# A change to a kernel

A Trainium2 kernel in raw Bass. Each change is traced through the code before it is run; then its result is given, and at the end why.

## The inputs

The reference program's inputs, by name, type and shape:

~~~text
L0_attn_target: float32 [1, 2048, 128]
L0_attn_w_qkv: float32 [128, 384]
L0_attn_w_proj: float32 [128, 128]
L0_attn_b_proj: float32 [128]
L0_attn_ln_gamma: float32 [128]
L0_attn_ln_beta: float32 [128]
L0_ffn_cn_w1: float32 [128, 128]
L0_ffn_cn_b1: float32 [128]
L0_ffn_cn_w2: float32 [128, 64]
L0_ffn_cn_b2: float32 [64]
L0_ffn_cn_w3: float32 [64, 32]
L0_ffn_cn_b3: float32 [32]
L0_ffn_cn_w4: float32 [32, 1]
L0_ffn_cn_b4: float32 [1]
L0_ffn_gc_w1: float32 [128, 64]
L0_ffn_gc_b1: float32 [64]
L0_ffn_gc_w2: float32 [64, 32]
L0_ffn_gc_b2: float32 [32]
L0_ffn_gc_w3: float32 [32, 1]
L0_ffn_gc_b3: float32 [1]
L0_ffn_adaptive_range: float32 [1]
L1_attn_w_qkv: float32 [128, 384]
L1_attn_b_qkv: float32 [384]
L1_attn_a_q: float32 [8, 16]
L1_attn_b_q: float32 [16, 8]
L1_attn_a_v: float32 [8, 16]
L1_attn_b_v: float32 [16, 8]
L1_attn_w_proj: float32 [128, 128]
L1_attn_b_proj: float32 [128]
L1_ffn_router: float32 [128, 8]
L1_ffn_experts_gate: float32 [8, 128, 64]
L1_ffn_experts_up: float32 [8, 128, 64]
L1_ffn_experts_down: float32 [8, 64, 128]
L1_ffn_shared_gate: float32 [128, 128]
L1_ffn_shared_up: float32 [128, 128]
L1_ffn_shared_down: float32 [128, 128]
~~~

## The kernel

This version passes the check below. Parts that the changes do not touch are left out, as marked.

~~~python
import itertools
import math
import numpy as np
import concourse.bass as bass
from concourse import mybir
from contextlib import ExitStack
fp32 = mybir.dt.float32
bf16 = mybir.dt.bfloat16
fp32r = mybir.dt.float32r
ALU = mybir.AluOpType
ACT = mybir.ActivationFunctionType
AX = mybir.AxisListType
P = 128
N = 2048
CW = 512
NC = N // CW
TW = 128
NT = N // TW
TPC = CW // TW
# ... lines 20 to 44 left out
def tile(t, i):
    return t[:, i * TW:(i + 1) * TW]
class Names:
    def __init__(self, nc, stack, prefix):
        self.nc, self.stack, self.prefix = nc, stack, prefix
    def sem(self, name):
        return self.stack.enter_context(self.nc.semaphore(f"{self.prefix}_{name}"))
    def sb(self, name, shape, dt):
        return self.stack.enter_context(self.nc.sbuf_tensor(f"{self.prefix}_{name}", shape, dt))
    def dram(self, name, shape, dt):
        return self.nc.dram_tensor(f"{self.prefix}_{name}", shape, dt, kind="Internal").ap()
class Constants:
    EARLY = ("cn_w1", "cn_w2", "cn_w3", "cn_w4", "gc_w1", "gc_w2", "gc_w3", "cn_b1", "cn_b2", "cn_b3", "cn_b4",
             "gc_b1", "gc_b2", "gc_b3", "arange")
    LORA = ("aqT", "bq", "avT", "bv", "wqT1", "wvT1", "bq1", "bv1", "wproj1", "bproj1")
    LATE = ("wqkv0", "wproj0", "bproj0", "gamma", "beta", "wqkv1", "bk1", "router", "s_gate", "s_up", "s_down")
    def __init__(self, nc, n, dram, k):
        self.nc, self.dram, self.k = nc, dram, k
        for name in self.EARLY + self.LORA + self.LATE:
            if name not in ("aqT", "avT"):
                k[name] = n.sb(name, list(dram[name].shape), fp32)
        for b, name in enumerate(("aqT", "avT")):
            k[name] = k["sums"][:, b, :].rearrange("p (u r) -> p u r", u=2)
        k["e_parts"] = n.sb("e_parts", [P, 2, 2, EXPERTS * ED], fp32r)
        k["x_parts"] = n.sb("x_parts", [P, 2, 2, CW], fp32r)
        k["e_down"] = n.sb("e_down", [P, EXPERTS // 2, P], fp32)
        k["centre_of"] = n.sb("centre_of", [P, P], fp32)
# ... lines 72 to 77 stand in the diff
        k["identb"] = n.sb("identb", [P, P], bf16)
        k["id32"] = n.sb("id32", [P, 32], bf16)
        k["select"] = n.sb("select", [P, 2, 3, 2, P], bf16)
        k["max_ones"] = n.sb("max_ones", [P, 1], fp32)
        k["mask_q"] = n.sb("mask_q", [P, 2 * TW], bf16)
        k["hidden"] = k["sq"][:, 0:CW].bitcast(bf16).rearrange("p (u j w) -> p u j w", u=2, j=2)
        k["ident_h"] = n.sb("ident_h", [P, 2, TW], bf16)
        k["hide_q"] = n.sb("hide_q", [P, 2, TW], bf16)
        k["pick"] = n.sb("pick", [3 * EXPERTS, EXPERTS // 2, 2, ED], bf16)
        k["spread"] = n.sb("spread", [HALF, SUB, HEADS, HD], fp32)
        k["maxparts"] = n.sb("maxparts", [P, TPC, P], bf16)
        k["q_all"] = n.sb("q_all", [P, PAIRS, N], bf16)
        k["k_all"] = n.sb("k_all", [P, PAIRS, N], bf16)
        k["v_op"] = n.sb("v_op", [P, NT, HEADS, VW], fp32)
# ... lines 92 to 96 left out
        self.filled, self.made, self.cleared = n.sem("filled"), n.sem("made"), n.sem("cleared")
# ... lines 98 to 132 left out
        nc.vector.tensor_scalar(k["wproj0"][:, :], k["wproj0"][:, :], k["fold"][:, 1:2], None, ALU.subtract)\
            .then_inc(self.folded, 1)
        dve.wait_ge(self.bias_mm, 1)
        nc.vector.tensor_copy(k["bproj0"][:, 0:1], column).then_inc(self.folded, 1)
    WEIGHTS_FOLDED, BIAS_FOLDED = 3, 4
    def sp_halves(self, sp):
        k = self.k
        sp.wait_ge(self.made, self.IDENT_MADE)
        for half, whole in (("ident_h", "identb"), ("hide_q", "mask_q")):
            for j in range(2):
                for h in range(2):
                    sp.dma_start(k[half][HALF * j:HALF * j + HALF, h, :], k[whole][HALF * h:HALF * h + HALF, -TW:])\
                        .then_inc(self.late_in, 16)
    EARLY_IN, LORA_IN, LATE_IN = 16 * len(EARLY), 16 * len(LORA), 16 * (len(LATE) + 1 + 8)
# ... lines 147 to 152 stand in the diff
        nc.vector.memset(k["var_of"][:, :], 1.0 / P).then_inc(self.filled, 1)
        dve.wait_ge(self.filled, 1)
        for j in range(2):
            nc.vector.memset(k["max_ones"][HALF * j + MAXROW:HALF * j + MAXROW + 3, :], 1.0).then_inc(self.filled, 1)
        nc.vector.memset(k["v_op"][:, :, :, :], 0.0).then_inc(self.filled, 1)
        dve.wait_ge(self.filled, 4)
        nc.vector.memset(k["v_op"][:, :, :, HD:HD + 1], 1.0).then_inc(self.filled, 1)
    FILLED = 5
    def pool(self, pool):
        k, made, cleared = self.k, self.made, self.cleared
        pool.memset(k["centre_of"][:, :], -1.0 / P)
        pool.memset(k["row_of"][:, :, :], 0.0)
        pool.memset(k["ident"][:, :], 0.0)
        pool.memset(k["identb"][:, :], 0.0)
# ... lines 167 to 173 left out
        pool.affine_select(out=k["row_of"][:, :, :], in_=k["row_of"][:, :, :], compare_op=ALU.not_equal, fill=1.0,
                           base=0, pattern=[[-32, TPC], [0, TW]], channel_multiplier=1).then_inc(made, 1)
# ... lines 176 to 179 left out
        pool.affine_select(out=k["mask_q"][:, TW:], in_=k["mask_q"][:, TW:], compare_op=ALU.is_ge, fill=MASK,
                           base=0, pattern=[[-1, TW]], channel_multiplier=1)
# ... lines 182 to 200 left out
        pool.wait_ge(cleared, self.ROWS_CLEARED)
        pool.memset(k["spread"][:, :, :, :], 1.0)
        pool.memset(k["pick"][:, :, :, :], 1.0).then_inc(cleared, 1)
        pool.wait_ge(cleared, 5)
        pool.affine_select(out=k["spread"][:, :, :, :], in_=k["spread"][:, :, :, :], compare_op=ALU.is_equal,
                           fill=0.0, base=0, pattern=[[-1, SUB], [-SUB, HEADS], [0, HD]], channel_multiplier=1)
        pool.affine_select(out=k["pick"][:, :, :, :], in_=k["pick"][:, :, :, :], compare_op=ALU.is_equal,
                           fill=0.0, base=0, pattern=[[-2, EXPERTS // 2], [-1, 2], [0, ED]],
                           channel_multiplier=1).then_inc(cleared, 1)
        for part in (1, 2):
            pool.wait_ge(cleared, 5 + part)
            pool.affine_select(out=k["pick"][:, :, :, :], in_=k["pick"][:, :, :, :], compare_op=ALU.not_equal,
                               fill=1.0, base=-EXPERTS * part, pattern=[[-2, EXPERTS // 2], [-1, 2], [0, ED]],
                               channel_multiplier=1).then_inc(cleared, 1)
# ... lines 215 to 221 stand in the diff
        self.squared = n.sem("squared")
        self.var_ready, self.std_ready, self.inverted = n.sem("var_ready"), n.sem("std_ready"), n.sem("inverted")
        self.spread, self.out = n.sem("spread"), n.sem("out")
    def pe_centre(self, pe, i, c, src, bank):
        pe.matmul(self.ps[:, bank, :], self.k["centre_of"][:, :], chunk(src, c), start=True, stop=True)\
            .then_inc(self.centre_ready, 1)
    def pe_var(self, pe, i, c, bank, apart=False):
        pe.wait_ge(self.squared, NC * i + c + 1)
        if not apart:
            pe.wait_ge(self.centred, NC * i + c + 1)
        for u in range(TPC):
            mm = pe.matmul(self.ps[32 * u:32 * u + 32, bank, 0:TW], self.k["var_of"][:, :], tile(self.k["sq"], TPC * c + u),
                           start=True, stop=True, skip_group_check=True)
        mm.then_inc(self.var_ready, 1)
    def pe_spread(self, pe, i, c, bank):
        pe.wait_ge(self.inverted, NC * i + c + 1)
        for u in range(TPC):
            mm = pe.matmul(tile(self.ps[:, bank, :], u), self.k["row_of"][:, u, :], self.std[:, c, :],
                           start=True, stop=True, skip_group_check=True)
        mm.then_inc(self.spread, 1)
    def dve_centre(self, dve, i, c, bank, squared_here=False):
        dve.wait_ge(self.centre_ready, NC * i + c + 1)
        if not squared_here:
            dve.wait_ge(self.squared, NC * i + c + 1)
        self.nc.vector.tensor_copy(chunk(self.k["cen"], c), self.ps[:, bank, :])\
            .then_inc(self.centred, 1)
    def dve_square(self, dve, i, c):
        dve.wait_ge(self.centred, NC * i + c + 1)
        cen = chunk(self.k["cen"], c)
        self.nc.vector.tensor_tensor(chunk(self.k["sq"], c), cen, cen, ALU.mult).then_inc(self.squared, 1)
# ... lines 252 to 257 stand in the diff
            .then_inc(self.out, 1)
    def dve_affine(self, dve, i, c, src, add_to, bank, done):
        dve.wait_ge(self.spread, NC * i + c + 1)
        cen = chunk(self.k["cen"], c)
        self.nc.vector.scalar_tensor_tensor(out=cen, in0=chunk(src, c), scalar=self.k["gamma"][:, 0:1], in1=self.ps[:, bank, :],
                                            op0=ALU.mult, op1=ALU.mult).then_inc(self.out, 1)
        dve.wait_ge(self.out, NC * i + c + 1)
        self.nc.vector.scalar_tensor_tensor(out=chunk(add_to, c), in0=cen, scalar=self.k["beta"][:, 0:1],
                                            in1=chunk(add_to, c), op0=ALU.add, op1=ALU.add).then_inc(done, 1)
    def act_square(self, act, i, c, bank):
        act.wait_ge(self.centre_ready, NC * i + c + 1)
        self.nc.scalar.activation(chunk(self.k["sq"], c), self.ps[:, bank, :], ACT.Square).then_inc(self.squared, 1)
    def act_square_of(self, act, c, src):
        self.nc.scalar.activation(chunk(self.k["sq"], c), chunk(src, c), ACT.Square).then_inc(self.squared, 1)
    def act_centre(self, act, i, c, bank):
        act.wait_ge(self.centre_ready, NC * i + c + 1)
# ... lines 274 to 280 stand in the diff
    def __init__(self, nc, n, ps, k, norm, ln, x_done, earlier):
        first = earlier is None
        self.nc, self.ps, self.k, self.norm, self.ln, self.x_done, self.first = nc, ps, k, norm, ln, x_done, first
        self.xn, self.x = k["xn"], k["x"]
        self.h1, self.h2, self.h3 = k["h1"], k["h2"], k["h3"]
        self.th, self.base, self.step, self.turned = k["th"], k["base"], k["step"], k["turned"]
        self.total = n.sb("total", [P, NC], fp32)
        self.g1, self.g2, self.gt = n.sb("g1", [H2, 1], fp32), n.sb("g2", [H3, 1], fp32), n.sb("gt", [P, 1], fp32)
        self.u, self.c0, self.c1 = n.sb("u", [P, 3], fp32), n.sb("c0", [P, 1], fp32), n.sb("c1", [P, 1], fp32)
        self.hb4, self.ghb3 = n.sb("hb4", [P, 1], fp32), n.sb("ghb3", [P, 1], fp32)
        if earlier is None:
            self.summed, self.halves = n.sem("summed"), n.sem("halves")
            self.g_mm, self.g_act, self.scal = n.sem("g_mm"), n.sem("g_act"), n.sem("scal")
# ... lines 294 to 305 left out
        self.use = 0 if earlier is None else 1
# ... lines 307 to 316 left out
    def pe(self, pe, begun):
        ps, k, xn = self.ps, self.k, self.xn
# ... lines 319 to 337 left out
        if self.first:
            pe.wait_ge(k["constants"].early_in, Constants.EARLY_IN)
        for s in range(self.start, self.end):
# ... lines 341 to 343 left out
            if s == self.start and not begun:
                for c in (2, 3):
                    pe.wait_ge(self.norm.centred, NC * self.ln + c + 1)
# ... lines 347 to 387 left out
            if self.first:
                pe.wait_ge(k["constants"].lora_in, Constants.LORA_IN)
                pe.wait_ge(k["constants"].made, Constants.IDENT_MADE)
# ... lines 391 to 405 left out
    def act(self, act):
        nc, ps, k = self.nc, self.ps, self.k
        def h1(s, c):
            act.wait_ge(self.w1_done, NC * s + c + 1)
            nc.scalar.activation(chunk(self.h1, c), ps[:, c, :], ACT.Gelu, bias=k["cn_b1"][:, 0:1]).then_inc(self.h1_ready, 1)
        def h2(s, g):
            act.wait_ge(self.w2_done, NC * s + 2 * g + 2)
            nc.scalar.activation(self.h2[:, g, :], ps[:, 2 * g, :], ACT.Gelu, bias=k["cn_b2"][:, 0:1])\
                .then_inc(self.h2_ready, 1)
        def h3(s, g):
            rows = slice(HALF * g, HALF * g + HALF)
            act.wait_ge(self.w3_done, NC * s + 2 * g + 2)
            nc.scalar.activation(self.h3[rows, :], ps[rows, 2 * g + 1, :], ACT.Gelu, bias=k["cn_b3"][rows, 0:1])\
                .then_inc(self.h3_ready, 1)
        def th(s, c):
# ... lines 421 to 423 left out
            nc.scalar.activation(chunk(self.th, c), ps[:, c, :], ACT.Tanh, bias=self.hb4[:, 0:1], scale=0.5)\
                .then_inc(self.th_ready, 1)
        if self.first:
            act.wait_ge(k["constants"].early_in, Constants.EARLY_IN)
# ... lines 428 to 430 left out
        if not self.first:
            act.wait_ge(k["constants"].e_split, Constants.E_SPLIT)
        for s in range(self.start, self.end):
# ... lines 434 to 450 left out
            nc.scalar.activation(self.g1[:, :], ps[0:H2, self.GLOBAL, 0:1], ACT.Gelu, bias=k["gc_b1"][:, 0:1],
                                 scale=1.0 / N).then_inc(self.g_act, 1)
            act.wait_ge(self.g_mm, 3 * self.use + 2)
            nc.scalar.activation(self.g2[:, :], ps[0:H3, self.GLOBAL, 1:2], ACT.Gelu, bias=k["gc_b2"][:, 0:1])\
# ... lines 455 to 457 left out
            nc.scalar.activation(self.gt[:, :], ps[:, self.GLOBAL, 2:3], ACT.Tanh, bias=self.ghb3[:, 0:1], scale=0.5)\
# ... lines 459 to 487 left out
        nc, ps, k = self.nc, self.ps, self.k
# ... lines 489 to 495 left out
        nc, ps, k = self.nc, self.ps, self.k
# ... lines 497 to 506 left out
        nc, ps, k = self.nc, self.ps, self.k
# ... lines 508 to 538 left out
class Experts:
    def __init__(self, nc, n, ps, k, norm, ln, next_ln, before, earlier):
        self.nc, self.ps, self.k, self.norm, self.ln, self.next_ln, self.before = nc, ps, k, norm, ln, next_ln, before
# ... lines 542 to 547 left out
        self.x_split = n.sem("x_split") if earlier is None else earlier.x_split
        self.x_base = 0 if earlier is None else 2 * NC
        shared = [(c, GROUPS - 1) for c in range(NC)]
        routed = [(c, g) for c in range(NC) for g in range(GROUPS - 1)]
        first = NC if before is None else NC - 1
# ... lines 553 to 562 left out
    def pe(self, pe):
        ps, k, xn, steps, before, norm = self.ps, self.k, self.xn, self.steps, self.before, self.norm
        turn = ps[:, self.TURN, :].bitcast(bf16)
        last = NC - 1
# ... lines 567 to 573 left out
        def gate_up(i):
            c, g = steps[i]
            shared = g == GROUPS - 1
            if shared:
                pe.wait_ge(norm.out, NC * self.ln + c + 1)
                if before is None and i < 2:
                    pe.wait_ge(norm.std_ready, NC * self.ln + i + 3)
# ... lines 581 to 608 left out
        def transposes(r):
# ... lines 610 to 613 left out
            for t in range(2 * TPC):
                mm = pe.transpose(turn[0:3 * EXPERTS, TW * t:TW * t + TW],
# ... lines 616 to 624 left out
        pe.wait_ge(k["constants"].late_in, Constants.LATE_IN)
        pe.wait_ge(k["constants"].cleared, Constants.ALL_CLEARED)
        pe.wait_ge(k["constants"].e_split, Constants.E_SPLIT)
        gate_up(0)
        router(0)
        if before is None:
# ... lines 631 to 633 left out
        else:
            pe.wait_ge(before.sums_ready, before.plan.count)
            before.pe_shares(pe, last, self.BC)
            norm.pe_spread(pe, self.ln, 2, self.SPARE)
            gate_up(1)
            before.pe_project(pe, last, self.BC)
        ln, x = self.next_ln, self.x
        for i in range(len(steps)):
# ... lines 642 to 645 left out
            if before is None:
# ... lines 647 to 650 left out
            else:
                if i == 0:
                    pe.wait_ge(before.out_done, before.done + NC)
                    norm.pe_centre(pe, self.ln, last, x, self.SPARE)
                elif i == 1:
                    norm.pe_var(pe, self.ln, last, self.SPARE)
                    transposes(0)
                elif i == 2:
                    norm.pe_spread(pe, self.ln, last, self.SPARE)
# ... lines 660 to 665 left out
            if ln is not None:
# ... lines 667 to 669 left out
                    norm.pe_centre(pe, ln, 0, x, self.SPARE)
                elif i == 12:
                    norm.pe_var(pe, ln, 0, self.SPARE)
                elif i == 14:
                    norm.pe_spread(pe, ln, 0, self.SPARE)
                    pe.wait_ge(self.added, self.finished(1))
                    pe.wait_ge(self.coef_ready, 2)
                    norm.pe_centre(pe, ln, 1, x, self.TURN)
                elif i == 18:
                    norm.pe_var(pe, ln, 1, self.TURN)
                    pe.wait_ge(norm.out, NC * ln + 1)
                    pe.wait_ge(self.added, self.finished(2))
                    norm.pe_centre(pe, ln, 2, x, self.SPARE)
        down(len(steps) - 1)
# ... lines 684 to 689 stand in the diff
            hi, lo = (k["x_parts"][:, c % 2, t, :] for t in range(2))
            pool.tensor_copy(hi, chunk(self.xn, c)).then_inc(self.x_split, 1)
            pool.wait_ge(self.x_split, self.x_base + 2 * c + 1)
            pool.tensor_tensor(lo, chunk(self.xn, c), hi, ALU.subtract).then_inc(self.x_split, 1)
    def act(self, act):
        nc, ps, k, before = self.nc, self.ps, self.k, self.before
        turn = ps[:, self.TURN, :].bitcast(bf16)
        def exponentials(r):
            tiles = slice(2 * TPC * r, 2 * TPC * r + 2 * TPC)
            act.wait_ge(self.lg_ready, r + 1)
            nc.scalar.activation(k["pr"][:, tiles, :], k["lg"][:, tiles, :], ACT.Exp).then_inc(self.exped, 1)
        def coefficients(r):
            act.wait_ge(self.turned, r + 1)
            nc.scalar.activation(k["coefT"][:, 2 * CW * r:2 * CW * r + 2 * CW], turn[0:3 * EXPERTS, :], ACT.Copy)\
                .then_inc(self.coef_ready, 1)
        for i in range(len(self.steps)):
            if i == 1:
                exponentials(0)
            if before is None:
# ... lines 709 to 726 left out
            if self.next_ln is not None:
# ... lines 728 to 733 left out
    def dve(self, dve):
        nc, ps, k, steps, before = self.nc, self.ps, self.k, self.steps, self.before
        last = NC - 1
# ... lines 737 to 805 left out
        norm, ln = self.norm, self.next_ln
# ... lines 807 to 810 left out
        if before is None:
# ... lines 812 to 820 left out
            shared(2)
            add(1)
            shared(3)
            add(2)
        else:
            before.dve_divide(dve, last, self.BC)
            probabilities(0)
            norm.dve_norm(dve, self.ln, 2, self.xn, self.SPARE)
            best(0, 0)
            before.dve_add(dve, last, self.BC)
            shared(1)
            best(0, 1)
            split(0)
# ... lines 834 to 840 stand in the diff
            if i in self.routed_no:
                routed(i)
            else:
                shared(i)
            if i - 1 in self.ends:
                add(i - 1)
            if i == 4 and before is not None:
                logits(1)
            elif i == 5:
                probabilities(1)
            elif i == 6:
                best(1, 0)
            elif i == 7:
                best(1, 1)
            elif i == 8:
                split(1)
# ... lines 857 to 864 stand in the diff
                elif i == 19:
                    norm.dve_centre(dve, ln, 2, self.SPARE)
        add(len(steps) - 1)
class Plan:
    AHEAD = 6
    def __init__(self, causal):
        self.causal = causal
        self.windows = [(p, c) for c in range(NC) for p in range(PAIRS)]
        self.count = len(self.windows)
        self.delay = 3 if causal else 2
        self.step_no, self.fill_no = {}, {}
        for n in range(self.count):
            for i in range(self.keys(n)):
# ... lines 878 to 897 left out
    def fills(self, n):
# ... lines 899 to 901 left out
        return [(q, j, CW if j < c else TW * (q + 1)) for q in range(TPC) for j in range(c + 1)]
    def first_query(self, n, kt):
        r = kt - TPC * self.windows[n][1]
        return (TW * r, True) if self.causal and r >= 0 else (0, False)
    def with_ends(self, order):
        last = max(i for i, o in enumerate(order) if o[0] == "fill")
        pieces = [("end", c, 2 * phase + half) for phase in range(3)
                  for c in range(NC - 1) for half in range(2)]
        room = sum(1 for o in order[last + 1:] if o[0] == "exp") - 2
        out, steps, done = order[:last + 1], 0, 0
        for o in order[last + 1:]:
# ... lines 913 to 997 left out
class Attention:
    ST, SUM, MX = 3, 3, 4
    KEPT = 4
    def __init__(self, nc, n, ps, k, causal, lora, weights, wproj, bproj, into, out_done, done, norm, ln, end_bank, earlier):
        self.nc, self.ps, self.k, self.causal, self.lora = nc, ps, k, causal, lora
# ... lines 1003 to 1005 left out
        self.done, self.norm, self.ln, self.end_bank = done, norm, ln, end_bank
        self.xn, self.num = k["xn"], k["cen"]
        self.rest = (k["cen"], k["sq"])
        self.bias = (k["bias_q"], k["bk1"])
# ... lines 1010 to 1027 left out
        self.sums_sent = [n.sem(f"sums_sent{a}") for a in range(self.KEPT)] if earlier is None else earlier.sums_sent
        self.sent_base = 0 if earlier is None else 16 * 4 * (plan.count // self.KEPT)
        last = chunk(k["cen"], NC - 1)
        self.kept = [k["sums"][:, 0, :], k["sums"][:, 1, :], last[:, 0:HALF_CW], last[:, HALF_CW:CW]]
        self.shares_in = [n.sem(f"shares_in{c}") for c in range(NC)] if earlier is None else earlier.shares_in
        self.shares_loaded = 32 if earlier is None else 64
        self.inverted, self.spread = n.sem("inverted"), n.sem("spread")
# ... lines 1035 to 1055 left out
        for bank, w in ((k_bank, 1), (q_bank, 0)):
# ... lines 1057 to 1072 left out
    def act_high(self, act, c):
        k_bank, q_bank = self.qk_banks(c)
        for i, bank, w in ((2 * c, k_bank, 1), (2 * c + 1, q_bank, 0)):
            act.wait_ge(self.qk_done, i + 1)
            out = chunk(self.k["part"][:, w, 0, :], c)
            if self.lora:
                self.nc.scalar.activation(out, self.ps[:, bank, :], ACT.Identity, bias=self.bias[w][:, 0:1])\
# ... lines 1080 to 1087 left out
    def act_values(self, act, c):
        act.wait_ge(self.v_done, c + 1)
        if self.causal and c == 0:
            act.wait_ge(self.k["constants"].filled, Constants.FILLED)
# ... lines 1092 to 1094 left out
    def dve_rest(self, dve, c):
        k_bank, q_bank = self.qk_banks(c)
        for i, bank, w in ((2 * c, k_bank, 1), (2 * c + 1, q_bank, 0)):
            dve.wait_ge(self.hi_ready, i + 1)
            hi, rest = chunk(self.k["part"][:, w, 0, :], c), chunk(self.rest[w], c)
            if self.lora:
                self.nc.vector.scalar_tensor_tensor(out=rest, in0=self.ps[:, bank, :], scalar=self.bias[w][:, 0:1], in1=hi,
# ... lines 1102 to 1104 left out
    def pool_low(self, pool, c):
        for i, w in ((2 * c, 1), (2 * c + 1, 0)):
            pool.wait_ge(self.mid_ready, i + 1)
            pool.tensor_tensor(chunk(self.k["part"][:, w, 2, :], c), chunk(self.rest[w], c),
                               chunk(self.k["part"][:, w, 1, :], c), ALU.subtract).then_inc(self.lo_ready, 1)
    def build_bank(self, b):
        return (0, 4, 1, 5, 0, 4)[b] if self.causal else self.BUILD_BANKS[b]
    def pe_build(self, pe, b):
        w, pair, c = self.built[b]
        rows = slice(32 * (pair // 2), 32 * (pair // 2) + 32)
        if self.causal and b == 0:
            pe.wait_ge(self.k["constants"].made, Constants.SELECT_MADE)
# ... lines 1117 to 1142 left out
    def act_build(self, act, b):
        w, pair, c = self.built[b]
        act.wait_ge(self.built_mm, b + 1)
        if self.causal and b == 1:
            act.wait_ge(self.k["constants"].cleared, Constants.ROWS_CLEARED)
        source = self.ps[:, self.build_bank(b), :]
        if w == 1:
            self.nc.scalar.activation(chunk(self.k["k_all"][:, pair, :], c), source, ACT.Identity,
                                      bias=self.k["max_ones"][:, 0:1]).then_inc(self.k_built, 1)
        else:
            self.nc.scalar.activation(chunk(self.k["q_all"][:, pair, :], c), source, ACT.Copy).then_inc(self.q_built, 1)
    def dve_build(self, dve, b):
        w, pair, c = self.built[b]
        dve.wait_ge(self.built_mm, b + 1)
        if self.causal and b == 0:
            dve.wait_ge(self.k["constants"].cleared, Constants.ROWS_CLEARED)
        self.nc.vector.tensor_scalar(chunk(self.k["k_all"][:, pair, :], c), self.ps[:, self.build_bank(b), :],
                                     self.k["max_ones"][:, 0:1], None, ALU.add).then_inc(self.k_built, 1)
    def pe_end(self, pe, c, piece):
        bank, half = self.end_bank + c, piece % 2
        cols = slice(HALF_CW * half, HALF_CW * half + HALF_CW)
        own = slice(CW * c + HALF_CW * half, CW * c + HALF_CW * half + HALF_CW)
        if piece < 2:
            if piece == 0 and c == 0:
                pe.wait_ge(self.mx_used, len(self.plan.steps))
            pe.wait_ge(self.inverted, c + 1)
            if self.causal and piece == 0 and c == 0:
                pe.wait_ge(self.k["constants"].cleared, Constants.ALL_CLEARED)
# ... lines 1171 to 1188 left out
        bank = self.end_bank + c
# ... lines 1190 to 1196 left out
    def pe_loop(self, pe):
        ps, k, plan, causal, ST, SUM, MX, NP = self.ps, self.k, self.plan, self.causal, self.ST, self.SUM, self.MX, self.NP
# ... lines 1199 to 1211 left out
        def fill(m, f):
# ... lines 1213 to 1225 left out
            q0 = CW * c + TW * qt
            for _ in range(plan.times(u)):
                for j in range(2):
                    head = slice(HALF * j, HALF * j + HALF)
                    mm = pe.matmul(ps[:, MX + 2 * (u % 2) + j, 0:width], q_all[head, pair, q0:q0 + TW],
                                   k_all[head, pair, CW * kc:CW * kc + width], start=True, stop=True)
            if causal and kc == c and qt >= 2:
                for h in range(2):
                    for j in range(2):
                        head = slice(HALF * j, HALF * j + HALF)
                        mm = pe.matmul(ps[:, MX + 2 * (u % 2) + j, width - TW:width], k["ident_h"][head, h, :],
# ... lines 1237 to 1253 left out
        def scores(m, i):
# ... lines 1255 to 1260 left out
            for j in range(2):
# ... lines 1262 to 1265 left out
                pe.matmul(ps[:, e % ST, q0:CW], k_all[head, pair, TW * i:TW * i + TW], q_max[m % 2][head, q0:CW],
                          start=True, stop=True).then_inc(self.st_filled, 1)
        def sum_values(t):
# ... lines 1269 to 1276 left out
            first = q0 // TW
# ... lines 1278 to 1290 left out
        if causal:
            pe.wait_ge(k["constants"].late_in, Constants.LATE_IN)
# ... lines 1293 to 1314 left out
    def pe_shares(self, pe, c, bank):
        pe.wait_ge(self.inverted, c + 1)
        if self.causal and c == 0:
            pe.wait_ge(self.k["constants"].cleared, Constants.ALL_CLEARED)
# ... lines 1319 to 1326 left out
    def dve_invert(self, dve, c):
        dve.wait_ge(self.shares_in[c], self.shares_loaded)
        self.nc.vector.reciprocal(self.k["den"][:, c, :], self.k["den"][:, c, :]).then_inc(self.inverted, 1)
# ... lines 1330 to 1336 left out
    def act_loop(self, act):
        nc, ps, k, plan, ST, SUM, NP = self.nc, self.ps, self.k, self.plan, self.ST, self.SUM, self.NP
# ... lines 1339 to 1346 left out
        for kind, m, i in plan.order:
# ... lines 1348 to 1352 left out
            elif kind == "build":
                self.act_build(act, m)
                if m == len(self.built) - 1:
                    nc.scalar.activation(k["warm"][:, 2:3], k["eps"][:, :], ACT.Exp)
# ... lines 1357 to 1375 left out
    def dve_loop(self, dve):
        nc, ps, k, plan, MX = self.nc, self.ps, self.k, self.plan, self.MX
# ... lines 1378 to 1385 left out
        for kind, m, f in plan.order:
# ... lines 1387 to 1395 left out
            if self.causal and kc == plan.windows[m][1] and qt < 2:
                for j in range(2):
                    reduce = nc.vector.tensor_tensor_reduce(
                        k["hidden"][:, u % 2, j, 0:width], ps[:, MX + 2 * (u % 2) + j, 0:width],
                        k["mask_q"][:, 2 * TW - width:], 1.0, LOWEST, ALU.add, ALU.max,
# ... lines 1401 to 1408 left out
            if f == len(plan.fills(m)) - 1:
                if self.causal or m == 0 or m == plan.count - 1:
                    join(m)
                if m == plan.count - 1:
                    for c in range(NC - 1):
                        self.dve_invert(dve, c)
    def pool_loop(self, pool):
# ... lines 1416 to 1431 left out
        filled, turned, done = -1, -1, 0
        for kind, m, i in plan.order:
            if kind == "fill" and i == plan.keys(m) - 1:
                filled = m
            elif kind == "turn":
                turned = m
            elif kind == "exp" and plan.step_no[m, i] in self.diagonal:
                t = plan.step_no[m, i]
                q0, _ = plan.first_query(m, i)
                own = prob[:, 2 * t % NP:2 * t % NP + 2, q0:q0 + TW]
                pool.wait_ge(self.st_used, plan.entry["exp", m, i] + 2)
                pool.affine_select(out=own, in_=own, compare_op=ALU.is_ge, fill=0.0, base=0,
                                   pattern=[[0, 2], [1, TW]], channel_multiplier=-1).then_inc(self.prob_masked, 1)
            if done <= filled and done <= turned + 1:
                split(done)
                done += 1
    def sp(self, sp):
# ... lines 1449 to 1493 left out
        if causal:
            sp.wait_ge(k["constants"].cleared, Constants.ROWS_CLEARED)
# ... lines 1496 to 1507 left out
        for m in range(plan.count):
            send_sums(m)
            if causal and m in (PAIRS, 2 * PAIRS):
# ... lines 1511 to 1513 left out
                if c == NC - 1:
                    k["constants"].sp_experts(sp)
# ... lines 1516 to 1520 left out
def macaron(nc, dram, out):
    with ExitStack() as stack:
        n = Names(nc, stack, "m")
        ps = stack.enter_context(nc.psum_tensor("ps", [P, 8, CW], fp32))
        k = {"x": n.sb("x", [P, N], fp32), "xn": n.sb("xn", [P, N], fp32)}
        x, xn = k["x"], k["xn"]
        k["cen"], k["sq"], k["warm"] = n.sb("cen", [P, N], fp32), n.sb("sq", [P, N], fp32), n.sb("warm", [P, 3], fp32)
        k["sums"] = n.sb("pv", [P, 2, HALF_CW], fp32)
        constants = k["constants"] = Constants(nc, n, dram, k)
# ... lines 1530 to 1546 left out
        small = [prob[:, 8 * CW + TW * b:8 * CW + TW * b + TW].rearrange("p (t e) -> p t e", e=EXPERTS) for b in range(8)]
# ... lines 1548 to 1553 left out
        k["std"] = n.sb("std", [P, NC, TW], fp32)
        norm, norm_m = Norm(nc, Names(nc, stack, "n"), ps, k), Norm(nc, Names(nc, stack, "nm"), ps, k, False)
        LN_M = 0
        LN_A, LN_B, LN_C, LN_D, LN_E, LN_F = range(6)
        ffn_a = Coupled(nc, Names(nc, stack, "af"), ps, k, norm, LN_A, x_done, None)
        wqkv0, wqkv1 = k["wqkv0"], k["wqkv1"]
        att_b = Attention(nc, Names(nc, stack, "ba"), ps, k, True, False,
                          [wqkv0[:, 0:P], wqkv0[:, P:2 * P], wqkv0[:, 2 * P:3 * P]],
                          k["wproj0"][:, :], k["bproj0"][:, 0:1], xn, att_done, 0, norm_m, LN_M, 4, None)
        ffn_c = Coupled(nc, Names(nc, stack, "cf"), ps, k, norm, LN_C, x_done, ffn_a)
        moe_d = Experts(nc, Names(nc, stack, "df"), ps, k, norm, LN_D, LN_E, None, None)
        att_e = Attention(nc, Names(nc, stack, "ea"), ps, k, False, True,
                          [k["wl"]["q"][:, :], wqkv1[:, P:2 * P], k["wl"]["v"][:, :]],
                          k["wproj1"][:, :], k["bias_o"][:, 0:1], x, x_done, E_DONE, norm, LN_F, 5, att_b)
        att_b.stage_norm, att_b.stage_ln, att_e.stage_norm, att_e.stage_ln = norm, LN_B, norm, LN_E
        moe_f = Experts(nc, Names(nc, stack, "ff"), ps, k, norm, LN_F, None, att_e, moe_d)
        with nc.Block() as block:
            @block.sync
            def _(sp):
                constants.sp(sp)
                ffn_a.sp(sp)
                constants.sp_halves(sp)
                att_b.sp(sp)
                ffn_c.sp(sp)
                att_e.sp(sp)
                for c in range(NC):
                    sp.wait_ge(moe_f.added, moe_f.finished(c))
                    sp.dma_start(chunk(out, c), chunk(x, c)).then_inc(stored, 16)
                sp.wait_ge(stored, 16 * NC)
# ... lines 1583 to 1596 stand in the diff
                def keep_clock(count):
                    for _ in range(count):
                        pe.matmul(ps[:, 2, :], k["identb"][:, :], k["maxparts"][:, :, :].rearrange("p q r -> p (q r)"),
                                  start=True, stop=True)
                pe.wait_ge(constants.filled, 3)
                pe.wait_ge(constants.made, Constants.CENTRE_MADE)
                for c in range(NC):
                    pe.wait_ge(constants.x_in[c], 16)
                    norm.pe_centre(pe, LN_A, c, x, c)
                for c in range(NC):
                    norm.pe_var(pe, LN_A, c, NC + c, True)
                pe.wait_ge(constants.made, Constants.ROWS_MADE)
                for c in (0, 1):
                    norm.pe_spread(pe, LN_A, c, c)
                ffn_a.pe(pe, False)
                for c in (0, 1, 2):
                    pe.wait_ge(x_done, A_DONE + c + 1)
                    norm.pe_centre(pe, LN_B, c, x, c)
                norm.pe_var(pe, LN_B, 0, NC + 0, True)
                pe.wait_ge(x_done, A_DONE + 4)
                norm.pe_centre(pe, LN_B, 3, x, 3)
                norm.pe_var(pe, LN_B, 1, NC + 1, True)
                norm.pe_spread(pe, LN_B, 0, 0)
                norm.pe_var(pe, LN_B, 2, NC + 2, True)
                norm.pe_spread(pe, LN_B, 1, 1)
                norm.pe_var(pe, LN_B, 3, NC + 3, True)
                pe.wait_ge(constants.late_in, Constants.LATE_IN)
                pe.wait_ge(norm.out, NC * LN_B + 1)
                att_b.pe_queries_keys(pe, 0)
                norm.pe_spread(pe, LN_B, 2, 2)
                pe.wait_ge(norm.out, NC * LN_B + 2)
                att_b.pe_queries_keys(pe, 1)
                norm.pe_spread(pe, LN_B, 3, 3)
                pe.wait_ge(norm.out, NC * LN_B + 3)
# ... lines 1631 to 1633 left out
                pe.wait_ge(norm.out, NC * LN_B + 4)
# ... lines 1635 to 1638 left out
                pe.matmul(ps[:, 2 * NC - 1, 0:1], k["centre_of"][:, :], k["bproj0"][:, 0:1], start=True, stop=True)\
                    .then_inc(constants.bias_mm, 1)
                def b_end(phase, c):
                    if phase == 0:
# ... lines 1643 to 1645 left out
                    elif phase == 1:
                        pe.wait_ge(constants.folded, Constants.BIAS_FOLDED)
                        att_b.pe_project(pe, c, NC + c)
                    elif phase == 2:
                        norm_m.pe_var(pe, LN_M, c, c, True)
                    elif phase == 3:
                        norm_m.pe_spread(pe, LN_M, c, NC + c)
                    elif phase == 4:
                        pe.wait_ge(x_done, B_DONE + c + 1)
                        norm.pe_centre(pe, LN_C, c, x, c)
                    elif phase == 5:
                        norm.pe_var(pe, LN_C, c, NC + c, True)
                    elif c < 2:
                        pe.wait_ge(norm.centred, NC * LN_C + c + 1)
                        norm.pe_spread(pe, LN_C, c, c)
# ... lines 1661 to 1665 left out
                for c in (0, 1, 2):
                    pe.wait_ge(x_done, C_DONE + c + 1)
                    norm.pe_centre(pe, LN_D, c, x, NC + c)
                norm.pe_var(pe, LN_D, 0, 0, True)
                pe.wait_ge(x_done, C_DONE + 4)
                norm.pe_centre(pe, LN_D, 3, x, NC + 3)
                norm.pe_var(pe, LN_D, 1, 1, True)
                norm.pe_spread(pe, LN_D, 0, NC)
                norm.pe_var(pe, LN_D, 2, 2, True)
                norm.pe_spread(pe, LN_D, 1, NC + 1)
                norm.pe_var(pe, LN_D, 3, 3, True)
                moe_d.pe(pe)
                att_e.pe_queries_keys(pe, 0)
                pe.wait_ge(moe_d.added, 2 * NC)
                norm.pe_centre(pe, LN_E, 3, x, Experts.DOWN)
                norm.pe_var(pe, LN_E, 2, Experts.SPARE)
                norm.pe_spread(pe, LN_E, 1, Experts.TURN)
                att_e.pe_values(pe, 0)
                norm.pe_var(pe, LN_E, 3, Experts.DOWN)
                norm.pe_spread(pe, LN_E, 2, Experts.SPARE)
                pe.wait_ge(norm.out, NC * LN_E + 2)
                att_e.pe_queries_keys(pe, 1)
                norm.pe_spread(pe, LN_E, 3, Experts.DOWN)
                att_e.pe_build(pe, 0)
                att_e.pe_build(pe, 1)
                att_e.pe_loop(pe)
                for c in (0, 1, 2):
                    norm.pe_var(pe, LN_F, c, 5 + c)
                for c in (0, 1):
                    norm.pe_spread(pe, LN_F, c, 5 + c)
                moe_f.pe(pe)
            @block.vector
            def _(dve):
                constants.dve(dve)
                for c in range(NC):
                    norm.dve_centre(dve, LN_A, c, c)
                for c in range(NC):
                    norm.dve_invert(dve, LN_A, c)
                norm.dve_norm(dve, LN_A, 0, xn, 0)
                norm.dve_norm(dve, LN_A, 1, xn, 1)
                ffn_a.dve_total(dve, 0)
                norm.dve_norm(dve, LN_A, 2, xn, 2)
                ffn_a.dve_total(dve, 1)
                norm.dve_norm(dve, LN_A, 3, xn, 3)
                ffn_a.dve_total(dve, 2)
                ffn_a.dve_total(dve, 3)
                ffn_a.dve(dve)
                def ffn_end(ffn, ln, bank):
                    ffn.dve_update(dve, ffn.end - 1, 2)
                    norm.dve_centre(dve, ln, 0, bank)
# ... lines 1716 to 1728 stand in the diff
                norm.dve_norm(dve, LN_B, 2, xn, 2)
                norm.dve_norm(dve, LN_B, 3, xn, 3)
                att_b.dve_rest(dve, 1)
                att_b.dve_rest(dve, 2)
                att_b.dve_build(dve, 0)
                att_b.dve_rest(dve, 3)
                att_b.dve_build(dve, 2)
                att_b.dve_build(dve, 4)
                att_b.dve_loop(dve)
                constants.dve_fold(dve, ps[:, 2 * NC - 1, 0:1])
                def b_end(phase, c):
                    if phase == 0:
                        att_b.dve_divide(dve, c, c)
                    elif phase == 1:
                        if c == 1:
# ... lines 1744 to 1755 stand in the diff
                    for c in range(NC):
                        if 0 <= t - c // 2 < 7:
                            b_end(t - c // 2, c)
                ffn_c.dve_total(dve, 0)
                ffn_c.dve_total(dve, 1)
                norm.dve_norm(dve, LN_C, 2, xn, 2)
                norm.dve_norm(dve, LN_C, 3, xn, 3)
                ffn_c.dve_total(dve, 2)
                ffn_c.dve_total(dve, 3)
# ... lines 1765 to 1784 stand in the diff
            @block.scalar
            def _(act):
                def warm(function):
                    col = (ACT.Sqrt, ACT.Gelu, ACT.Exp).index(function)
                    nc.scalar.activation(k["warm"][:, col:col + 1], k["eps"][:, :], function)
                act.wait_ge(constants.filled, 3)
                warm(ACT.Sqrt)
                for c in range(NC):
                    norm.act_square(act, LN_A, c, c)
                for c in range(NC):
                    norm.act_root(act, LN_A, c, NC + c)
# ... lines 1796 to 1802 stand in the diff
                    norm.act_square(act, ln, 3, bank + 3)
                    for c in range(1, NC):
                        norm.act_root(act, ln, c, NC - bank + c)
                    if then is not None:
                        warm(then)
                ffn_end(LN_B, 0, ACT.Exp)
                for c in (0, 1):
                    att_b.act_high(act, c)
                    att_b.act_middle(act, c)
                att_b.act_high(act, 2)
                att_b.act_build(act, 1)
                att_b.act_high(act, 3)
                att_b.act_build(act, 3)
                att_b.act_build(act, 5)
# ... lines 1817 to 1823 stand in the diff
                        norm_m.act_square_of(act, c, xn)
                    elif phase == 2:
                        norm_m.act_root(act, LN_M, c, c)
                    elif phase == 4:
                        norm.act_square(act, LN_C, c, c)
                        norm.act_centre(act, LN_C, c, c)
                    elif phase == 5:
                        norm.act_root(act, LN_C, c, NC + c)
                for t in range(8):
                    for c in range(NC):
                        if 0 <= t - c // 2 < 7:
                            b_end(t - c // 2, c)
                warm(ACT.Gelu)
# ... lines 1837 to 1843 stand in the diff
                norm.act_square(act, LN_E, 3, Experts.DOWN)
                att_e.act_middle(act, 0)
                norm.act_root(act, LN_E, 2, Experts.SPARE)
                norm.act_root(act, LN_E, 3, Experts.DOWN)
                att_e.act_values(act, 0)
                att_e.act_high(act, 1)
                att_e.act_middle(act, 1)
# ... lines 1851 to 1857 stand in the diff
def layout(inputs):
    f = {name: np.asarray(a) for name, a in inputs.items()}
    col = lambda name, times=1: np.tile(f[name].reshape(-1, 1), (times, 1))
    z = {"x": f["L0_attn_target"][0].T}
    for i in (1, 2):
        z[f"cn_w{i}"] = f[f"L0_ffn_cn_w{i}"]
        z[f"gc_w{i}"] = f[f"L0_ffn_gc_w{i}"]
        z[f"gc_b{i}"] = col(f"L0_ffn_gc_b{i}")
    z["cn_w3"] = np.tile(f["L0_ffn_cn_w3"], (2, 1))
    z["cn_w4"] = np.tile(f["L0_ffn_cn_w4"], (4, P))
    z["gc_w3"] = np.tile(f["L0_ffn_gc_w3"], (1, P))
    z["cn_b1"], z["cn_b2"], z["cn_b3"] = col("L0_ffn_cn_b1"), col("L0_ffn_cn_b2", 2), col("L0_ffn_cn_b3", 4)
    z["cn_b4"], z["gc_b3"] = col("L0_ffn_cn_b4", P), col("L0_ffn_gc_b3", P)
# ... lines 1871 to 1889 left out
def kernel(**inputs):
# ... lines 1891 to 1894 left out
    dram = {name: nc.dram_tensor(f"in_{name}", a.shape, mybir.dt.from_np(a.dtype), kind="ExternalInput").ap()
# ... lines 1896 to 1900 left out
~~~

## The check

Each version is built for the chip and then run in the instruction-level simulator with its race detector on. The run must end, and the outputs must be finite and agree with the reference within bounds. A version can fail by a data race, a semaphore race, a deadlock, NaN or inf, wrong values, a read of memory that it has not written, or a refusal by the build. The simulator fills memory that was never written with NaN and refuses most reads of bytes that still belong to an earlier tile.

## Change 1, to the kernel above

~~~diff
--- before.py
+++ after.py
@@ -72,6 +72,7 @@
         k["var_of"] = n.sb("var_of", [P, 32], fp32)
         k["row_of"] = n.sb("row_of", [P, TPC, TW], fp32)
         k["eps"] = n.sb("eps", [P, 1], fp32)
+        k["power"] = n.sb("power", [P, TW], fp32)
         k["fold"] = n.sb("fold", [P, 2], fp32)
         k["sign"] = n.sb("sign", [P, 1], fp32)
         k["ident"] = n.sb("ident", [P, P], fp32)
@@ -147,6 +148,7 @@
     def dve(self, dve):
         nc, k = self.nc, self.k
         nc.vector.memset(k["eps"][:, :], EPS)
+        nc.vector.memset(k["power"][:, :], -0.5)
         for b, sign in enumerate((1.0, -1.0, -1.0, 1.0)):
             nc.vector.memset(k["sign"][32 * b:32 * b + 32, :], sign)
         nc.vector.memset(k["max_ones"][:, :], 0.0)
@@ -215,7 +217,7 @@
     SELECT_MADE, ROWS_CLEARED, ALL_CLEARED = 18, 4, 8
 class Norm:
     def __init__(self, nc, n, ps, k, centres=True):
-        self.nc, self.ps, self.k = nc, ps, k
+        self.nc, self.ps, self.k, self.centres = nc, ps, k, centres
         self.std = k["std"]
         if centres:
             self.centre_ready, self.centred = n.sem("centre_ready"), n.sem("centred")
@@ -252,6 +254,9 @@
     def dve_invert(self, dve, i, c):
         dve.wait_ge(self.std_ready, NC * i + c + 1)
         self.nc.vector.reciprocal(self.std[:, c, :], self.std[:, c, :]).then_inc(self.inverted, 1)
+    def pool_power(self, pool, i, c):
+        pool.wait_ge(self.std_ready, NC * i + c + 1)
+        pool.tensor_tensor(self.std[:, c, :], self.std[:, c, :], self.k["power"][:, :], ALU.pow).then_inc(self.inverted, 1)
     def dve_norm(self, dve, i, c, dst, bank):
         dve.wait_ge(self.spread, NC * i + c + 1)
         self.nc.vector.tensor_tensor(chunk(dst, c), chunk(self.k["cen"], c), self.ps[:, bank, :], ALU.mult)\
@@ -274,7 +279,8 @@
         self.nc.scalar.activation(chunk(self.k["cen"], c), self.ps[:, bank, :], ACT.Copy).then_inc(self.centred, 1)
     def act_root(self, act, i, c, bank):
         act.wait_ge(self.var_ready, NC * i + c + 1)
-        self.nc.scalar.activation(self.std[:, c, :], self.ps[:, bank, 0:TW], ACT.Sqrt, bias=self.k["eps"][:, 0:1])\
+        function = ACT.Sqrt if self.centres and i == 0 else ACT.Identity
+        self.nc.scalar.activation(self.std[:, c, :], self.ps[:, bank, 0:TW], function, bias=self.k["eps"][:, 0:1])\
             .then_inc(self.std_ready, 1)
 class Coupled:
     SUMS, GLOBAL, LORA = 7, 7, 6
@@ -684,6 +690,8 @@
     def pool(self, pool):
         k = self.k
         for c in range(NC):
+            if c == 2 and self.before is not None:
+                self.norm.pool_power(pool, self.ln, NC - 1)
             pool.wait_ge(self.norm.out, NC * self.ln + c + 1)
             if c >= 2:
                 pool.wait_ge(self.up_done, self.steps.index((c - 2, GROUPS - 2)) + 1)
@@ -834,7 +842,6 @@
             shared(2)
             norm.dve_centre(dve, self.ln, last, self.SPARE)
             add(0)
-            norm.dve_invert(dve, self.ln, last)
             add(1)
             norm.dve_norm(dve, self.ln, last, self.xn, self.SPARE)
         for i in range(self.begin, len(steps)):
@@ -857,8 +864,6 @@
             if ln is not None:
                 if i == 11:
                     norm.dve_centre(dve, ln, 0, self.SPARE)
-                elif i == 14:
-                    norm.dve_invert(dve, ln, 0)
                 elif i == 16:
                     norm.dve_norm(dve, ln, 0, self.xn, self.SPARE)
                     norm.dve_centre(dve, ln, 1, self.TURN)
@@ -1583,14 +1588,32 @@
             @block.gpsimd
             def _(pool):
                 constants.pool(pool)
+                pool.wait_ge(constants.filled, 1)
+                for c in range(NC):
+                    norm.pool_power(pool, LN_B, c)
                 for c in range(NC):
                     att_b.pool_low(pool, c)
                 att_b.pool_loop(pool)
                 constants.pool_experts(pool)
+                for t in range(8):
+                    for c in range(NC):
+                        if t - c // 2 == 2:
+                            norm_m.pool_power(pool, LN_M, c)
+                        elif t - c // 2 == 5:
+                            norm.pool_power(pool, LN_C, c)
+                for c in range(NC):
+                    norm.pool_power(pool, LN_D, c)
                 moe_d.pool(pool)
-                for c in range(NC):
+                norm.pool_power(pool, LN_E, 0)
+                norm.pool_power(pool, LN_E, 1)
+                att_e.pool_low(pool, 0)
+                norm.pool_power(pool, LN_E, 2)
+                norm.pool_power(pool, LN_E, 3)
+                for c in range(1, NC):
                     att_e.pool_low(pool, c)
                 att_e.pool_loop(pool)
+                for c in range(NC - 1):
+                    norm.pool_power(pool, LN_F, c)
                 moe_f.pool(pool)
             @block.tensor
             def _(pe):
@@ -1716,13 +1739,9 @@
                     ffn.dve_update(dve, ffn.end - 1, 3)
                     norm.dve_centre(dve, ln, 1, bank + 1)
                     norm.dve_centre(dve, ln, 2, bank + 2)
-                    norm.dve_invert(dve, ln, 0)
                     norm.dve_centre(dve, ln, 3, bank + 3)
-                    norm.dve_invert(dve, ln, 1)
                     norm.dve_norm(dve, ln, 0, xn, bank)
-                    norm.dve_invert(dve, ln, 2)
                     norm.dve_norm(dve, ln, 1, xn, bank + 1)
-                    norm.dve_invert(dve, ln, 3)
                 ffn_a.dve_bias(dve)
                 ffn_end(ffn_a, LN_B, 0)
                 att_b.dve_rest(dve, 0)
@@ -1744,12 +1763,8 @@
                             att_b.dve_invert(dve, NC - 1)
                         dve.wait_ge(constants.folded, Constants.BIAS_FOLDED)
                         att_b.dve_add(dve, c, NC + c)
-                    elif phase == 2:
-                        norm_m.dve_invert(dve, LN_M, c)
                     elif phase == 3:
                         norm_m.dve_affine(dve, LN_M, c, xn, x, NC + c, x_done)
-                    elif phase == 5:
-                        norm.dve_invert(dve, LN_C, c)
                     elif phase == 6 and c < 2:
                         norm.dve_norm(dve, LN_C, c, xn, c)
                 for t in range(8):
@@ -1765,20 +1780,14 @@
                 ffn_c.dve(dve)
                 ffn_end(ffn_c, LN_D, NC)
                 moe_d.dve(dve)
-                norm.dve_invert(dve, LN_E, 1)
                 att_e.dve_rest(dve, 0)
                 norm.dve_centre(dve, LN_E, 3, Experts.DOWN)
                 norm.dve_norm(dve, LN_E, 1, xn, Experts.TURN)
-                norm.dve_invert(dve, LN_E, 2)
-                norm.dve_invert(dve, LN_E, 3)
                 norm.dve_norm(dve, LN_E, 2, xn, Experts.SPARE)
                 att_e.dve_rest(dve, 1)
                 norm.dve_norm(dve, LN_E, 3, xn, Experts.DOWN)
                 att_e.dve_loop(dve)
-                norm.dve_invert(dve, LN_F, 0)
-                norm.dve_invert(dve, LN_F, 1)
                 norm.dve_norm(dve, LN_F, 0, xn, 5)
-                norm.dve_invert(dve, LN_F, 2)
                 norm.dve_norm(dve, LN_F, 1, xn, 6)
                 att_e.dve_invert(dve, 3)
                 moe_f.dve(dve)
@@ -1796,7 +1805,6 @@
                 warm(ACT.Gelu)
                 ffn_a.act(act)
                 def ffn_end(ln, bank, then):
-                    warm(ACT.Sqrt)
                     for c in range(3):
                         norm.act_square(act, ln, c, bank + c)
                     norm.act_root(act, ln, 0, NC - bank)
@@ -1817,7 +1825,6 @@
                 att_b.act_middle(act, 2)
                 att_b.act_middle(act, 3)
                 att_b.act_loop(act)
-                warm(ACT.Sqrt)
                 def b_end(phase, c):
                     if phase == 1:
                         act.wait_ge(att_done, c + 1)
@@ -1837,7 +1844,6 @@
                 ffn_c.act(act)
                 ffn_end(LN_D, NC, None)
                 moe_d.act(act)
-                warm(ACT.Sqrt)
                 norm.act_root(act, LN_E, 1, Experts.TURN)
                 norm.act_square(act, LN_E, 2, Experts.SPARE)
                 att_e.act_high(act, 0)
@@ -1851,7 +1857,6 @@
                 att_e.act_build(act, 0)
                 att_e.act_build(act, 1)
                 att_e.act_loop(act)
-                warm(ACT.Sqrt)
                 for c in (0, 1, 2):
                     norm.act_root(act, LN_F, c, 5 + c)
                 moe_f.act(act)
~~~

### Trace

1. The diff, in order.
- `power` is a new [P, 128] fp32 SBUF tensor, 512 bytes per partition, filled with -0.5 on the vector queue.
- `Norm` records `centres`. `pool_power` is added: it waits on `std_ready`, rewrites `std[:, c, :]` as a power, and increments `inverted`.
- `act_root` uses Sqrt only for `norm` with i == 0, else Identity.
- `Experts.pool` gains one power (chunk 3) at c == 2 when `before` is set. `Experts.dve` loses two inverts.
- The gpsimd block gains powers for LN_B, LN_M, LN_C, LN_D, LN_E and LN_F.
- The vector block loses the matching `dve_invert` calls. The scalar block loses four `warm(ACT.Sqrt)` calls.

2. Are the bytes of `power` written before the first read? The memset comes before the `var_of` memset, which performs the first `filled` increment. The gpsimd queue waits `constants.filled, 1`. The next `filled` increment comes from `max_ones`, after `dve.wait_ge(self.filled, 1)`, so the value 1 comes only from `var_of`. The earlier memset rides on the same strict-FIFO vector queue, as `eps` does for ACT. This closes.

3. Operands: `pool_power` reads and writes SBUF only (`std`, `power`), fp32, [128, 128] on all three. The Trainium skill's GPSIMD page forbids only PSUM here, and none is touched. It does not say whether `pow` is accepted there; nothing printed shows a refusal. Each Q7 core stays on its own 16 partitions, so the page's warning on cross-core reads does not apply.

4. Values: Identity gives var + eps, and the power -0.5 gives 1/sqrt. LN_A keeps Sqrt on ACT and `reciprocal` on DVE. LN_M has i == 0 but `centres` False, so it takes Identity and a power. Every other layer's removed invert has one power: B four, M four, C four, D four, E four, F three plus one in `Experts.pool`. The counts match `NC * i + c + 1`.

5. Is `inverted` a semaphore race with two incrementing engines? DVE brings it to 4 for LN_A. The first Pool increment waits `std_ready` >= 5, which needs LN_B's variance, issued on PE after LN_A's spreads and all of `ffn_a`. The two sets are ordered.

6. Can the Pool order hang? For t = 2 and 3 it issues M0 to M3, for t = 5 and 6 C0 to C3, the phase order of the other engines. In LN_E, Pool does E0, E1, `pool_low(0)`, E2, E3. ACT does `act_middle(act, 0)` before roots E2 and E3, and PE's spread 1 precedes its spread 2, so no cycle appears. In `moe_f` the power for chunk 3 stands after the splits of chunks 0 and 1 and needs the variance that PE issues at i == 1; PE's spread of it is at i == 2, and DVE's norm follows. The inner waits of `pool_experts` and some PE lines are left out; no cycle is visible.

7. What went with the removed inverts on DVE? Formerly `inverted` for LN_B came from DVE, behind the centre copies in its FIFO: the old order was centre 1, centre 2, invert 0, centre 3, invert 1. So `pe_spread`, whose only wait is `pe.wait_ge(self.inverted, NC * i + c + 1)`, also knew that DVE had finished copying the centre bank. Now `inverted` comes from Pool. Does its chain still include the copy?

8. LN_B chunk 0: PE centres into bank 0. ACT squares from bank 0. DVE copies bank 0 into `cen` after `squared`. `pe_var(pe, LN_B, 0, NC + 0, True)` has `apart` True, so `if not apart:` skips the wait on `centred`. Then come ACT root and Pool power, and PE spreads into bank 0. The copy is in none of these. However, PE earlier executed `pe.wait_ge(x_done, A_DONE + 4)`, and DVE issues `norm.dve_centre(dve, ln, 0, bank)` before `ffn.dve_update(dve, ffn.end - 1, 3)`. The fourth update completing behind the copy in a strict FIFO closes bank 0.

9. LN_B chunk 1: PE centres into bank 1. The copy `norm.dve_centre(dve, ln, 1, bank + 1)` stands after update 3, so `A_DONE + 4` does not cover it. PE then runs centre 3, var 1 (apart, bank 5), spread 0, var 2 (apart, bank 6), then `norm.pe_spread(pe, LN_B, 1, 1)` into bank 1. Its wait is `inverted` >= 4 * 1 + 1 + 1 = 6. The sixth increment is Pool's B1, which waits `std_ready` >= 6, from ACT's root 1, which waits `var_ready` >= 6, from a matmul that waits `squared` >= 6. ACT's square 3 sits before root 1 and waits only for PE's centre 3. No link waits on `centred`.

10. Could another wait order it? PE's first `norm.out` wait, `NC * LN_B + 1`, stands after var 3, later than spread 1. It does cover spreads 2 and 3: DVE's norm 0 follows centres 1, 2 and 3. The spread of chunk 1 stays uncovered. Thus PE's write of bank 1 and DVE's read of bank 1, same 128 partitions, are unordered. The skill's PSUM page treats a TensorE write beside a VectorE read on one bank and quadrant as a collision.

11. The others: LN_D repeats it in `norm.pe_spread(pe, LN_D, 1, NC + 1)`, with bank 5 copied after update 3. LN_C has an explicit `pe.wait_ge(norm.centred, NC * LN_C + c + 1)` for its first two chunks. LN_E and LN_F call `pe_var` without `apart`, so `centred` is in their chain.

12. The buffer `std` itself is safe: ACT's next root of a chunk needs a PE variance issued after that chunk's spread, which waited for Pool.

13. Weighing: the deadlock, value and operand suspicions find no support. The missing order on bank 1 in LN_B holds on every schedule as an absent edge, even where timing would usually let DVE finish first, so the race detector should report it as soon as that spread runs.

Verdict before the run: it fails with a data race (chance of passing: 6 in 100).

### Result

The version failed with a data race.

~~~text
PsumBankConflict: PSUM bank conflict (core 0): PE WRITE(ps) and the earlier DVE READ(ps) both use PSUM bank 1, partitions 0-31, and nothing orders them: the earlier instruction is DVE instruction #83 and engine PE is only synchronized with DVE instructions through #82.
Prior Instruction I-14406 : DVE TensorCopy wait:S[n_squared]>=6 out=[dt.float32@m_cen_set+512:[[2048, 128], [1, 512]]] in=[dt.float32@ps_set+512:[[4096, 128], [1, 512]]]  update:S[n_centred]++1
Current Instruction I-2069 :  PE Matmult wait:S[n_inverted]>=6 out=[dt.float32@ps_set+512:[[4096, 128], [1, 128]]] in=[dt.float32@m_std_set+128:[[512, 128], [1, 128]], dt.float32@m_row_of_set:[[512, 128], [1, 128]]] start_tensor_calc=True stop_tensor_calc=True tile_size=(128, 128) tile_position=(0, 0) 
~~~

## Trying a fix

Step 9 found this: DVE #83, waiting `n_squared` >= 6, is LN_B's chunk 1 copy; PE's `n_inverted` >= 6 spread overwrites bank 1, ordered only through #82. A repair needs `centred` >= 6 before it, and >= 14 for LN_D's twin in step 11.

~~~diff
--- before.py
+++ after.py
@@ -1642,4 +1642,5 @@
                 norm.pe_spread(pe, LN_B, 0, 0)
                 norm.pe_var(pe, LN_B, 2, NC + 2, True)
+                pe.wait_ge(norm.centred, NC * LN_B + 2)
                 norm.pe_spread(pe, LN_B, 1, 1)
                 norm.pe_var(pe, LN_B, 3, NC + 3, True)
@@ -1696,4 +1697,5 @@
                 norm.pe_spread(pe, LN_D, 0, NC)
                 norm.pe_var(pe, LN_D, 2, 2, True)
+                pe.wait_ge(norm.centred, NC * LN_D + 2)
                 norm.pe_spread(pe, LN_D, 1, NC + 1)
                 norm.pe_var(pe, LN_D, 3, 3, True)
~~~

Each new wait counts the copy of chunk 1, so PE's write follows DVE's read. That copy needs only centre 1, its square and update 3, all independent of spread 1, so no cycle arises. Later DVE increments follow the counted ones. Spreads 2 and 3 of LN_B stand behind `norm.out`; those of LN_D likely do too, in left-out lines. An order lost in LN_E, LN_F or the experts remains the main risk. Chance of passing: 84 in 100.

The patched version passed the check.

The run confirms that no reported race, hang or wrong value remains; the patched version was not run on a chip. The patch cures the fault and gives up only the overlap of spread 1, and of the PE instructions queued behind it, with the copy of that bank. The LN_D line was not tested alone, so its need rests on the code. The forecast's "those of LN_D likely do too" guessed at left-out lines, which the pass does not prove. No other place to mend shows.

## Why change 1 failed

Before the change, `norm.dve_invert(dve, ln, 1)` stood behind `norm.dve_centre(dve, ln, 1, bank + 1)` in the vector queue, so its increment of `inverted` also told PE that the copy had read the bank.

The Trainium skill's PSUM page gives the rule: a TensorE write overlapping a VectorE read on one bank and quadrant raises `PSUM_COLLISION` and spoils the read. A spread landing early would also overwrite data not yet copied, so a run on a chip could give wrong results; not run.

The trace in hindsight. Steps 7 and 9 decided it, and both hold; step 11 named the second place by the same reading.

Step 8's close rests on `dve_update` incrementing `x_done`, whose lines are left out; PE's knowledge ending just before the copy of chunk 1 fits it, and the patched version passes with no wait added for chunk 0. Step 6's "no cycle is visible" also rests on left-out lines; the patched version shows that the simulator found no hang, and that the build took `pow` on Pool, step 3's open doubt.

LN_D chunk 1 in bank 5 lacks the same edge in the printed lines, and the second added wait supplies it.

To carry over. When a step moves from one engine to another, list what its old queue position ordered besides its own data, here the PSUM copy ahead of the invert, and check that every later access that conflicts with that work, here the PE write to the same bank, is still ordered after it, by a wait of its own or through another chain.
